# A change to a kernel

A Trainium2 kernel in Tile for eight cores. Each change is traced through the code before it is run; then its result is given, and at the end why.

## The inputs

From the reference program:

~~~python
kernel_name = 'mk_seq_preln_d1_jaxref_r4_847eed'
~~~

The reference program's inputs, by name, type and shape, before any split over the cores:

~~~text
L0_attn_hidden_states: bfloat16 [4, 1024, 512]
L0_attn_attn_norm_w: bfloat16 [512]
L0_attn_q_w: bfloat16 [512, 512]
L0_attn_k_w: bfloat16 [512, 512]
L0_attn_v_w: bfloat16 [512, 1024]
L0_attn_g_w: bfloat16 [512, 1024]
L0_attn_o_w: bfloat16 [1024, 512]
L0_attn_gnorm_w: bfloat16 [128]
L0_attn_mlp_norm_w: bfloat16 [512]
L0_attn_gate_w: bfloat16 [512, 2816]
L0_attn_down_w: bfloat16 [1408, 512]
L0_ffn_w_gate: bfloat16 [512, 2048]
L0_ffn_w_up: bfloat16 [512, 2048]
L0_ffn_w_down: bfloat16 [2048, 512]
~~~

## The kernel

This version passes the check below.

~~~python
import ml_dtypes
import numpy as np
from concourse import bass, mybir
from concourse.libnrt import (
    PhysicalAddress,
    get_dma_mask_from_physical,
    logical_to_physical_core_id,
)
F = mybir.ActivationFunctionType
A = mybir.AluOpType
BF = mybir.dt.bfloat16
F32 = mybir.dt.float32
U16 = mybir.dt.uint16
POOL, SP = mybir.EngineType.Pool, mybir.EngineType.SP
MANUAL = {mybir.EngineType.PE, mybir.EngineType.DVE, mybir.EngineType.Activation}
ORDERED = MANUAL | {POOL}
GROUP = [list(range(8))]
bf16 = ml_dtypes.bfloat16
D, H, DK, DV, T, INTER, FF = 512, 8, 64, 128, 512, 1408, 2048
def input_shard_spec():
    return {"L0_attn_hidden_states": (("core_a", "core_b"), "hbm", None)}
def _peer(arm, r):
    ph = logical_to_physical_core_id(
        arm.logical - arm.logical % 8 + r, arm.node_id_4, trn_type="TRN2"
    )
    return PhysicalAddress.from_phys(ph), get_dma_mask_from_physical(arm.pa.phys, ph)
def _inbound(arm, r):
    ph = logical_to_physical_core_id(
        arm.logical - arm.logical % 8 + r, arm.node_id_4, trn_type="TRN2"
    )
    return bin(get_dma_mask_from_physical(ph, arm.pa.phys)).count("1")
def _tables():
    gamma = 1.0 - 2.0 ** (-5.0 - np.arange(H))
    inv = 1.0 / 10000.0 ** (np.arange(0, DK, 2) / DK)
    p = np.arange(128)
    sgn = np.where(p % 64 < 32, -1.0, 1.0)
    rqs, rks, epss = [], [], []
    for half in range(2):
        t = np.arange(T) + T * half
        ang = t[None, :] * inv[p % 32][:, None]
        cos, sin = np.cos(ang), np.sin(ang) * sgn[:, None]
        rqs.append(np.stack([cos, sin], 1) * DK**-0.5)
        rk = np.zeros((128, 4, 2, T))
        for ft in range(4):
            g = gamma[2 * ft + p // 64][:, None] ** (T - t[None, :].astype(np.float64))
            rk[:, ft, 0] = cos * g
            rk[:, ft, 1] = sin * g
        rks.append(rk)
        ii = (np.arange(4)[None, :] * 128 + p[:, None]).astype(np.float64) + T * half
        epss.append(1e-6 * gamma[None, None, :] ** (2.0 * (T - ii[:, :, None])))
    perm = np.zeros((128, 128))
    perm[p, p ^ 32] = 1.0
    caus = (p[None, :] >= p[:, None]).astype(np.float64)
    return (
        np.concatenate(rqs).reshape(256, 1024).astype(bf16),
        np.concatenate(rks).reshape(256, 4096).astype(bf16),
        np.concatenate([np.eye(128), perm, caus], 1).astype(bf16),
        np.concatenate(epss).reshape(256, 32).astype(np.float32),
    )
def kernel(tc, ins, outs):
    nc = tc.nc
    g = {k[3:]: v for k, v in ins.items()}
    x_in, out = g["attn_hidden_states"], outs[0]
    rq_np, rk_np, mats_np, eps_np = _tables()
    rq_d = nc.inline_tensor(rq_np, name="rope_q")
    rk_d = nc.inline_tensor(rk_np, name="rope_k")
    mats_d = nc.inline_tensor(mats_np, name="mats")
    eps_d = nc.inline_tensor(eps_np, name="epst")
    def load(dst, src):
        nc.sync.dma_start(out=dst, in_=src)
    def wview(name):
        return g[name].rearrange("(k p) n -> p k n", p=128)
    with (
        tc.sbuf_pool(name="keep", bufs=1) as kp,
        tc.psum_pool(name="ps", bufs=8) as pp,
    ):
        def psum(dt=F32):
            return pp.tile([128, 512 if dt == F32 else 1024], dt, name="ps", tag="ps")
        warm = kp.tile([128, T], BF, name="warm")
        nc.vector.memset(warm[:], 0.0)
        x = kp.tile([128, 4, D], BF, name="x")
        xs = x_in[0].rearrange("(t p) d -> p t d", p=128)
        mats = kp.tile([128, 384], BF, name="mats_s")
        ident, perm, caus = mats[:, 0:128], mats[:, 128:256], mats[:, 256:384]
        nwa = kp.tile([4, 128], BF, name="nwa")
        nwb = kp.tile([5, 128], BF, name="nwb")
        load(x[:, 0], xs[:, 0])
        load(x[:, 1], xs[:, 1])
        load(mats[:, 0:256], mats_d[:, 0:256])
        load(nwa[:], g["attn_attn_norm_w"].rearrange("(a p) -> a p", p=128))
        epst = kp.tile([128, 4, 8], F32, name="epst_s")
        mhalf = kp.tile([128, 16], F32, name="mhalf")
        nc.vector.memset(mhalf[:], -0.5)
        xp = kp.tile([128, 4, D], F32, name="xp")
        r = kp.tile([128, 4, D], F32, name="r")
        hmT = kp.tile([128, 4, T], BF, name="hmT")
        act = kp.tile([128, 11, T], BF, name="act")
        gate_w = kp.tile([128, 4, 2 * INTER], BF, name="gate_w")
        down_w = kp.tile([128, 11, D], BF, name="down_w")
        wn = kp.tile([128, 16], F32, name="wn")
        V = nc.vector
        ts4 = [slice(t * 128, t * 128 + 128) for t in range(4)]
        def transpose4(dst_ps, src):
            for kt in range(src.shape[-1] // 128):
                nc.tensor.transpose(dst_ps[:, ts(kt)], src[:, ts(kt)], ident)
        def rsqrt(dst, src, eps):
            nc.gpsimd.tensor_scalar(dst, src, eps, None, A.add)
            nc.gpsimd.tensor_tensor(dst, dst, mhalf[:, 0 : dst.shape[-1]], A.pow)
        def ts(i):
            return slice(i * 128, i * 128 + 128)
        def quad(ap_):
            return ap_.rearrange("p (a b) -> p a b", a=4)
        def mlp(ft, lo, hi):
            pg, pu = psum(), psum()
            n = hi - lo
            for dst, off in ((pg, 0), (pu, INTER)):
                for kt in range(4):
                    nc.tensor.matmul(
                        dst[:, 0:n], lhsT=gate_w[:, kt, off + ft * 128 : off + ft * 128 + 128],
                        rhs=hmT[:, kt, lo:hi], start=(kt == 0), stop=(kt == 3),
                    )
            sg = kp.tile([128, T], BF, name="sg", bufs=3)
            nc.scalar.activation(sg[:, 0:n], pg[:, 0:n], F.Silu)
            V.tensor_tensor(act[:, ft, lo:hi], pu[:, 0:n], sg[:, 0:n], A.mult)
        with (
            tc.sbuf_pool(name="attn", bufs=1) as ap,
            tc.manual_schedule(engines=ORDERED),
        ):
            k_w = ap.tile([128, 4, D], BF, name="k_w")
            q_w = ap.tile([128, 4, D], BF, name="q_w")
            v_w = ap.tile([128, 4, 2 * D], BF, name="v_w")
            g_w = ap.tile([128, 4, 2 * D], BF, name="g_w")
            rk = ap.tile([128, 4, 2, T], BF, name="rk")
            rq = ap.tile([128, 2, T], BF, name="rq")
            o_w = ap.tile([128, 8, D], BF, name="o_w")
            load(k_w[:], wview("attn_k_w"))
            load(v_w[:, :, 0:512], wview("attn_v_w")[:, :, 0:512])
            load(x[:, 2], xs[:, 2])
            load(x[:, 3], xs[:, 3])
            load(v_w[:, :, 512:1024], wview("attn_v_w")[:, :, 512:1024])
            load(nwb[0:4, :], g["attn_mlp_norm_w"].rearrange("(a p) -> a p", p=128))
            load(nwb[4:5, :], g["attn_gnorm_w"].rearrange("(a p) -> a p", p=128))
            rows = bass.ds((nc.sync.partition_id() % 2) * 128, 128)
            load(rk[:], rk_d[rows, :].rearrange("p (a b c) -> p a b c", a=4, b=2))
            load(q_w[:], wview("attn_q_w"))
            load(rq[:], rq_d[rows, :].rearrange("p (b c) -> p b c", b=2))
            load(mats[:, 256:384], mats_d[:, 256:384])
            load(g_w[:], wview("attn_g_w"))
            load(epst[:], eps_d[rows, :].rearrange("p (a b) -> p a b", a=4))
            load(o_w[:], wview("attn_o_w"))
            wps = psum()
            def warmup(n, cols):
                for _ in range(n):
                    nc.tensor.matmul(
                        wps[:, 0:cols], lhsT=warm[:, 0:128], rhs=warm[:, 0:cols],
                        start=True, stop=True,
                    )
            mv = ap.tile([128, 4, 2], F32, name="mv")
            sd = ap.tile([128, 4], F32, name="sd")
            rs0 = ap.tile([128, 4], F32, name="rs0")
            r1 = ap.tile([128, 4], F32, name="r1")
            nm = ap.tile([128, 4], F32, name="nm")
            hT3 = ap.tile([128, 3, T], BF, name="hT3")
            hT1 = ap.tile([128, T], BF, name="hT1")
            hT = [hT3[:, k] for k in range(3)] + [hT1[:]]
            sts, xh0 = {}, {}
            def bns(tt):
                sts[tt] = ap.tile([128, 6], F32, name="st", bufs=4)
                V.bn_stats(sts[tt][:], x[:, tt])
            def aggr(tt):
                one = slice(tt, tt + 1)
                V.bn_aggr(mv[:, tt], sts[tt][:])
                V.tensor_scalar(
                    sd[:, one], mv[:, tt, 1:2], 1.0 + 1e-6, 1e-11, A.mult, A.add
                )
                nc.scalar.activation(sd[:, one], sd[:, one], F.Sqrt)
            def normed(tt):
                one = slice(tt, tt + 1)
                V.reciprocal(rs0[:, one], sd[:, one])
                scaled(tt)
            def scaled(tt):
                xh = ap.tile([128, D], BF, name="xh", bufs=4)
                V.tensor_scalar(
                    xh[:], x[:, tt], mv[:, tt, 0:1], rs0[:, tt : tt + 1],
                    A.subtract, A.mult,
                )
                xh0[tt] = xh
            def pool_scale(tt):
                one = slice(tt, tt + 1)
                V.bn_aggr(mv[:, tt], sts[tt][:])
                nc.gpsimd.tensor_scalar(
                    sd[:, one], mv[:, tt, 1:2], 1.0 + 1e-6, 1e-11, A.mult, A.add
                )
                nc.gpsimd.tensor_tensor(rs0[:, one], sd[:, one], mhalf[:, 0:1], A.pow)
            def xtr(tt):
                pt, p1 = psum(BF), psum(BF)
                for kt in range(4):
                    dst = p1[:, 0:128] if kt == 3 else pt[:, ts(kt)]
                    nc.tensor.transpose(dst, xh0[tt][:, ts(kt)], ident)
                xh0[tt] = pt, p1
            def evac(tt):
                pt, p1 = xh0[tt]
                if tt < 2:
                    nc.scalar.activation(
                        hT1[:, ts(tt)], p1[:, 0:128], F.Copy, scale=w1[:, 3:4]
                    )
                else:
                    V.tensor_scalar(hT1[:, ts(tt)], p1[:, 0:128], w1[:, 3:4], None, A.mult)
                V.tensor_tensor(
                    hT3[:, :, ts(tt)], quad(pt[:, 0:512])[:, 0:3],
                    w1[:, 0:3].unsqueeze(2).broadcast_to([128, 3, 128]), A.mult,
                )
            kr = ap.tile([128, 4, T], BF, name="kr")
            qr = ap.tile([128, 4, T], BF, name="qr")
            v = ap.tile([128, 4, 2 * D], BF, name="v")
            gs = ap.tile([128, 4, 2 * D], BF, name="gs")
            raws = {}
            def proj(w, ft, key, lo, hi):
                p1 = psum()
                n = hi - lo
                for kt in range(4):
                    nc.tensor.matmul(
                        p1[:, 0:n], lhsT=w[:, kt, ts(ft)], rhs=hT[kt][:, lo:hi],
                        start=(kt == 0), stop=(kt == 3),
                    )
                if key not in raws:
                    raws[key] = ap.tile([128, T], BF, name="raw", bufs=5)
                nc.scalar.activation(raws[key][:, lo:hi], p1[:, 0:n], F.Copy)
            def swap(key):
                raw = raws[key]
                sw = ap.tile([128, T], BF, name="sw", bufs=3)
                for b in range(4):
                    c = b ^ 1
                    nc.gpsimd.tensor_copy(
                        sw[b * 32 : b * 32 + 32], raw[c * 32 : c * 32 + 32]
                    )
                raws["s", key] = sw
            def pswap(key):
                p2 = psum()
                nc.tensor.matmul(p2[:], lhsT=perm, rhs=raws[key][:], start=True, stop=True)
                raws["s", key] = p2
            def rope(key, res, ft, cs, sn):
                raw, sw = raws.pop(key), raws.pop(("s", key))
                t1 = ap.tile([128, T], BF, name="t1", bufs=3)
                t2 = ap.tile([128, T], BF, name="t2", bufs=3)
                V.tensor_tensor(t1[:], raw[:], cs, A.mult)
                V.tensor_tensor(t2[:], sw[:], sn, A.mult)
                V.tensor_tensor(res[:, ft], t1[:], t2[:], A.add)
            def krope(ft):
                rope(("k", ft), kr, ft, rk[:, ft, 0], rk[:, ft, 1])
            def qrope(ft):
                rope(("q", ft), qr, ft, rq[:, 0], rq[:, 1])
            def tokproj(w, dst, fn, tt, hf):
                p1 = psum()
                cols = slice(hf * 512, hf * 512 + 512)
                for kt in range(4):
                    nc.tensor.matmul(
                        p1[:], lhsT=hT[kt][:, ts(tt)], rhs=w[:, kt, cols],
                        start=(kt == 0), stop=(kt == 3),
                    )
                nc.scalar.activation(dst[:, tt, cols], p1[:], fn)
            snap = []
            for i in range(4):
                s = ap.tile([128, 4, 256], BF, name=f"snap{i}")
                nc.gpsimd.memset(s[:], 0.0)
                snap.append(s)
            recv = ap.tile([128, 4, 256], BF, name="recv")
            nc.gpsimd.memset(recv[:], 0.0)
            kT = ap.tile([128, 4, D], BF, name="kT")
            U = []
            def state(tt):
                if not U:
                    U.extend([psum(), psum()])
                for pr in range(4):
                    nc.tensor.matmul(
                        U[pr // 2][:, (pr % 2) * 256 : (pr % 2) * 256 + 256],
                        lhsT=kT[:, tt, ts(pr)],
                        rhs=v[:, tt, pr * 256 : pr * 256 + 256],
                        start=(tt == 0 and pr % 2 == 0), stop=(tt == 3),
                        skip_group_check=True,
                    )
                for u in range(2):
                    uv = U[u][:].rearrange("p (a b) -> p a b", a=2)
                    for hh in range(2):
                        rows = slice(hh * 64, hh * 64 + 64)
                        dst, src = snap[tt][rows, u * 2 : u * 2 + 2, ts(hh)], uv[rows, :, ts(hh)]
                        if u and tt < 3:
                            V.tensor_copy(dst, src)
                        else:
                            nc.scalar.activation(dst, src, F.Copy)
            def ktrans_ft(tt):
                pt = psum(BF)
                for ft in range(4):
                    nc.tensor.transpose(pt[:, ts(ft)], kr[:, ft, ts(tt)], ident)
                V.tensor_copy(kT[:, tt], pt[:, 0:512])
            def gp(i):
                tokproj(g_w, gs, F.Silu, i // 2, i % 2)
            def vp(i):
                tokproj(v_w, v, F.Copy, i // 2, i % 2)
            def kp_(ft, lo, hi):
                proj(k_w, ft, ("k", ft), lo, hi)
            def qp(ft):
                proj(q_w, ft, ("q", ft), 0, T)
            def shift():
                nc.gpsimd.tensor_tensor(nm[:], mv[:, :, 0], r1[:], A.mult)
                nc.gpsimd.tensor_scalar(nm[:], nm[:], -1.0, None, A.mult)
            def base(c):
                one = slice(c, c + 1)
                nc.scalar.activation(
                    xp[:, c], x[:, c], F.Identity, scale=r1[:, one], bias=nm[:, one]
                )
            bns(0)
            aggr(0)
            warmup(8, 512)
            pw = psum(BF)
            nc.tensor.transpose(pw[:, 0:4], nwa[:], ident[0:4, 0:4])
            w1, w2, wgn = wn[:, 0:4], wn[:, 4:8], wn[:, 8:9]
            warmup(1, 128)
            normed(0)
            xtr(0)
            V.tensor_copy(w1, pw[:, 0:4])
            bns(1)
            evac(0)
            aggr(1)
            normed(1)
            warmup(1, 512)
            for ft in range(4):
                kp_(ft, 0, 128)
            with tc.collective(
                replica_groups=GROUP, shared_outs=[recv[:]], sems=1,
                alternate_barrier_sems=True,
            ) as cc:
                xtr(1)
                evac(1)
                vp(0)
                bns(2)
                pool_scale(2)
                bns(3)
                pool_scale(3)
                scaled(2)
                for ft in range(4):
                    kp_(ft, 128, 256)
                scaled(3)
                rsqrt(r1[:], mv[:, :, 1], 1e-5)
                shift()
                vp(2)
                nc.scalar.activation(sd[:, 2:3], sd[:, 0:1], F.Silu)
                xtr(2)
                evac(2)
                vp(1)
                xtr(3)
                pw2 = psum(BF)
                nc.tensor.transpose(pw2[:, 0:5], nwb[:], ident[0:5, 0:5])
                evac(3)
                V.tensor_copy(wn[:, 4:9], pw2[:, 0:5])
                vp(3)
                kp_(0, 256, 512)
                kp_(1, 256, 512)
                swap(("k", 1))
                kp_(2, 256, 512)
                pswap(("k", 0))
                krope(0)
                kp_(3, 256, 512)
                pswap(("k", 2))
                krope(2)
                vp(4)
                swap(("k", 3))
                base(0)
                krope(1)
                krope(3)
                vp(5)
                vp(6)
                vp(7)
                ktrans_ft(0)
                ktrans_ft(1)
                qp(0)
                swap(("q", 0))
                state(0)
                ktrans_ft(2)
                qp(1)
                swap(("q", 1))
                state(1)
                ktrans_ft(3)
                qrope(0)
                qp(2)
                swap(("q", 2))
                state(2)
                qrope(1)
                qp(3)
                state(3)
                for arm in tc.SwitchCoreId([POOL], n=128):
                    me = arm.logical % 8
                    if me % 2 == 0:
                        pa, mask = _peer(arm, me + 1)
                        cc.remote_dma(
                            recv[:].rearrange("p a b -> p (a b)"),
                            snap[3][:].rearrange("p a b -> p (a b)"),
                            remote_sem=cc.sems[0],
                            pid=pa.pnc, routing_id=pa.rid, dma_engine_mask=mask,
                        )
                    else:
                        cc.wait_entry_barrier(synchronizes=[recv[:]])
                        cc.wait_inc(
                            cc.sems[0], _inbound(arm, me - 1), acquire=[recv[:]]
                        )
            nc.gpsimd.memset(gate_w[:, 0, 0:1], 0.0)
            nc.gpsimd.memset(down_w[:, 0, 0:1], 0.0)
            load(gate_w[:], wview("attn_gate_w"))
            load(down_w[:], wview("attn_down_w"))
            Tc = [recv]
            def carry(c):
                s = ap.tile([128, 4, 256], BF, name=f"Tc{c}")
                eng = V if c == 3 else nc.gpsimd
                eng.tensor_tensor(s[:], snap[c - 1][:], recv[:], A.add)
                Tc.append(s)
            scs, pos, ogs = {}, {}, {}
            def scores(c):
                sc = ap.tile([128, 2, 4, 128], BF, name="sc", bufs=4)
                for par in range(2):
                    p1 = psum()
                    rows = slice(par * 64, par * 64 + 64)
                    for i in range(4):
                        nc.tensor.matmul(
                            p1[:, ts(i)], lhsT=kr[rows, i, ts(c)],
                            rhs=qr[rows, i, ts(c)], start=True, stop=True,
                        )
                    V.tensor_tensor(
                        sc[:, par], quad(p1[:]),
                        caus.unsqueeze(1).broadcast_to([128, 4, 128]), A.mult,
                    )
                scs[c] = sc
            def attend(c):
                sc = scs.pop(c)
                for u in range(2):
                    p1 = psum()
                    for i in range(4):
                        h = u * 4 + i
                        nc.tensor.matmul(
                            p1[:, ts(i)], lhsT=sc[:, h % 2, h // 2], rhs=v[:, c, ts(h)],
                            start=(i == 0), stop=False, skip_group_check=True,
                        )
                    for b in range(2):
                        pr = u * 2 + b
                        nc.tensor.matmul(
                            p1[:, b * 256 : b * 256 + 256],
                            lhsT=qr[:, pr, ts(c)], rhs=Tc[c][:, pr],
                            start=False, stop=True, skip_group_check=True,
                        )
                    pos[c, u] = p1
            def squares(c, u):
                ss = ap.tile([128, 4], F32, name="ss", bufs=6)
                rs = ap.tile([128, 4], F32, name="rs", bufs=6)
                for i in range(4):
                    jk = ap.tile([128, 128], BF, name="jk", bufs=2)
                    nc.scalar.activation(
                        jk[:], pos[c, u][:, ts(i)], F.Square, scale=DV**-0.5,
                        accum_out=ss[:, i : i + 1],
                    )
                nc.gpsimd.tensor_tensor(
                    ss[:], ss[:], epst[:, c, u * 4 : u * 4 + 4], A.add
                )
                nc.gpsimd.tensor_tensor(rs[:], ss[:], mhalf[:, 0:4], A.pow)
                rss[c, u] = rs
            rss = {}
            def ogate(c, u):
                if u == 0:
                    ogs[c] = ap.tile([128, 2 * D], BF, name="og", bufs=2)
                rs, p1 = rss.pop((c, u)), pos.pop((c, u))
                for i in range(4):
                    h = u * 4 + i
                    V.scalar_tensor_tensor(
                        ogs[c][:, ts(h)], p1[:, ts(i)], rs[:, i : i + 1],
                        gs[:, c, ts(h)], A.mult, A.mult,
                    )
            oTs, ops_, hms = {}, {}, {}
            def otrans(c, us=(0, 1)):
                if c not in oTs:
                    pt = psum(BF)
                    p1 = psum(BF)[:, 0:512] if c == 3 else pt[:, 512:1024]
                    oTs[c] = (pt[:, 0:512], p1), [
                        ap.tile([128, 4, 128], BF, name=f"oT{u}", bufs=3)
                        for u in range(2)
                    ]
                for u in us:
                    transpose4(oTs[c][0][u], ogs[c][:, u * 512 : u * 512 + 512])
            def half(t, u):
                return t[u][:].rearrange("p a b -> p (a b)")
            def oTa(c):
                pts, oT = oTs[c]
                nc.scalar.activation(half(oT, 0), pts[0], F.Copy, scale=wgn)
            def oTb(c):
                pts, oT = oTs[c]
                V.tensor_scalar(half(oT, 1), pts[1], wgn, None, A.mult)
            def oproj(c, us=(0, 1)):
                if 0 in us:
                    ops_[c] = psum()
                for h in (u * 4 + i for u in us for i in range(4)):
                    nc.tensor.matmul(
                        ops_[c][:], lhsT=oTs[c][1][h // 4][:, h % 4], rhs=o_w[:, h],
                        start=(h == 0), stop=(h == 7),
                    )
            def resid(c):
                V.tensor_tensor(r[:, c], ops_.pop(c)[:], xp[:, c], A.add)
            def rsq(c):
                jk2 = ap.tile([128, D], BF, name="jk2")
                s2 = ap.tile([128, 3], F32, name="s2", bufs=4)
                nc.scalar.activation(
                    jk2[:], r[:, c], F.Square, scale=D**-0.5, accum_out=s2[:, 0:1]
                )
                rsqrt(s2[:, 1:2], s2[:, 0:1], 1e-6)
                rss[c] = s2
            def hmid(c):
                hm = ap.tile([128, D], BF, name="hm", bufs=2)
                V.tensor_scalar(hm[:], r[:, c], rss.pop(c)[:, 1:2], None, A.mult)
                hms[c] = hm
            def htrans(c):
                pt = psum(BF)
                transpose4(pt, hms.pop(c))
                V.tensor_tensor(
                    hmT[:, :, ts(c)], quad(pt[:, 0:512]),
                    w2.unsqueeze(2).broadcast_to([128, 4, 128]), A.mult,
                )
                nc.gpsimd.tensor_tensor(r[:, c], r[:, c], x[:, c], A.add)
            gp(0)
            pswap(("q", 3))
            qrope(3)
            gp(1)
            qrope(2)
            gp(2)
            carry(1)
            carry(2)
            scores(0)
            scores(1)
            gp(3)
            attend(0)
            squares(0, 0)
            squares(0, 1)
            attend(1)
            squares(1, 0)
            squares(1, 1)
            scores(2)
            gp(4)
            ogate(0, 0)
            gp(5)
            ogate(0, 1)
            carry(3)
            attend(2)
            squares(2, 0)
            squares(2, 1)
            scores(3)
            ogate(1, 0)
            gp(6)
            otrans(0)
            oTa(0)
            oTb(0)
            ogate(1, 1)
            attend(3)
            squares(3, 0)
            squares(3, 1)
            base(1)
            ogate(2, 0)
            oproj(0)
            otrans(1)
            oTa(1)
            ogate(2, 1)
            oTb(1)
            gp(7)
            resid(0)
            otrans(2)
            oTa(2)
            oTb(2)
            rsq(0)
            ogate(3, 0)
            oproj(1)
            resid(1)
            rsq(1)
            base(2)
            hmid(0)
            oproj(2, [0])
            otrans(3, [0])
            oTa(3)
            ogate(3, 1)
            oproj(2, [1])
            hmid(1)
            otrans(3, [1])
            oTb(3)
            htrans(0)
            oproj(3, [0])
            htrans(1)
            oproj(3, [1])
            resid(2)
            rsq(2)
            base(3)
            hmid(2)
            resid(3)
            rsq(3)
            mlp(0, 0, 256)
            mlp(1, 0, 256)
            htrans(2)
            hmid(3)
            mlp(2, 0, 256)
            mlp(3, 0, 256)
            mlp(4, 0, 256)
            htrans(3)
            for ft in range(5, 11):
                mlp(ft, 0, 256)
            for ft in range(11):
                mlp(ft, 256, 512)
        with (
            tc.sbuf_pool(name="ffn", bufs=1, reuse_waits="tile") as fp,
            tc.manual_schedule(engines=MANUAL),
        ):
            parts = [(0, 0, 512), (1, 0, 512)]
            parts += [(tt, lo, lo + 256) for tt in (2, 3) for lo in (0, 256)]
            every = [
                fp.tile([128, 8, hi - lo], BF, name=f"every{i}")
                for i, (tt, lo, hi) in enumerate(parts)
            ]
            h2T = fp.tile([128, 4, T], BF, name="h2T")
            wg = fp.tile([128, 4, FF], BF, name="wg")
            wu = fp.tile([128, 4, FF], BF, name="wu")
            wd = fp.tile([128, 4, 4, D], BF, name="wd")
            load(wg[:], wview("ffn_w_gate"))
            load(wu[:], wview("ffn_w_up"))
            load(
                wd[:],
                g["ffn_w_down"].rearrange("(b p q) n -> p b q n", p=128, q=4),
            )
            xhs = {}
            def mdown(tt, *mid):
                p1 = psum()
                for ft in range(11):
                    if ft == 4:
                        for fn, arg in mid:
                            fn(arg)
                    nc.tensor.matmul(
                        p1[:], lhsT=act[:, ft, ts(tt)], rhs=down_w[:, ft],
                        start=(ft == 0), stop=(ft == 10),
                    )
                V.tensor_tensor(r[:, tt], p1[:], r[:, tt], A.add)
                st = fp.tile([128, 6], F32, name="st2", bufs=2)
                mv2 = fp.tile([128, 4], F32, name="mv2", bufs=4)
                V.bn_stats(st[:], r[:, tt])
                V.bn_aggr(mv2[:, 0:2], st[:])
                rsqrt(mv2[:, 3:4], mv2[:, 1:2], 1e-5)
                xh = fp.tile([128, D], BF, name="xh2", bufs=2)
                V.tensor_scalar(
                    xh[:], r[:, tt], mv2[:, 0:1], mv2[:, 3:4], A.subtract, A.mult
                )
                xhs[tt] = xh
            def xtrans(tt):
                pt = psum(BF)
                transpose4(pt, xhs.pop(tt))
                nc.scalar.activation(h2T[:, :, ts(tt)], quad(pt[:, 0:512]), F.Copy)
            wgv = wg[:].rearrange("p k (b n q) -> p k b q n", b=4, q=4)
            wuv = wu[:].rearrange("p k (b n q) -> p k b q n", b=4, q=4)
            hhs, hss = {}, {}
            def gateup(gb, q, lo, hi):
                n = hi - lo
                w = 256 // n
                if q == 0:
                    hhs[gb, lo] = (
                        fp.tile([128, 4, 256], BF, name="hh", bufs=3),
                        fp.tile([128, 4, 256], BF, name="a", bufs=3),
                    )
                hh, a = (t_[:, q : q + w, 0:n] for t_ in hhs[gb, lo])
                pg, pu = psum(), psum()
                for dst, wv in ((pg, wgv), (pu, wuv)):
                    for i in range(w):
                        for kt in range(4):
                            nc.tensor.matmul(
                                dst[:, i * n : i * n + n],
                                lhsT=wv[:, kt, gb, q + i], rhs=h2T[:, kt, lo:hi],
                                start=(i == 0 and kt == 0), stop=(kt == 3),
                                skip_group_check=True,
                            )
                sg = kp.tile([128, T], BF, name="sg", bufs=3)
                nc.scalar.activation(sg[:, 0:256], pg[:, 0:256], F.Silu)
                def grp(t_):
                    return t_[:, 0:256].rearrange("p (i t) -> p i t", i=w)
                def mult():
                    V.tensor_tensor(hh, grp(pu), grp(sg), A.mult)
                def mag():
                    nc.scalar.activation(a, hh, F.Abs)
                return mult, mag
            def flip(dst, src):
                nc.scalar.activation(dst, src, F.Copy, scale=-1.0, bias=1.0)
            def sparsify(gb, lo, hi, eng):
                hh, a = hhs.pop((gb, lo))
                n = hi - lo
                sl = slice(0, n)
                def tmp(name, *shape, bufs=2):
                    return fp.tile([128, *shape, 256], BF, name=name, bufs=bufs)[..., sl]
                hs = fp.tile([128, 4, 256], BF, name="hs", bufs=6)
                for tt in range(lo // 128, hi // 128):
                    hss[gb, tt] = hs[:, :, tt * 128 - lo : tt * 128 - lo + 128]
                av = a[:].rearrange("p (i j) t -> p i j t", j=2)[:, :, :, sl]
                mx, mn, g2 = tmp("mx", 2), tmp("mn", 2), tmp("g2", 2, 2)
                dd, D2 = tmp("dd", 2, bufs=1), tmp("D2", 2)
                kpm = tmp("kpm", 2, 2)
                V.tensor_tensor(mx, av[:, :, 0], av[:, :, 1], A.max)
                V.tensor_tensor(mn, av[:, :, 0], av[:, :, 1], A.min)
                V.tensor_tensor(g2[:, :, 1], av[:, :, 0], av[:, :, 1], A.is_ge)
                flip(g2[:, :, 0], g2[:, :, 1])
                yield
                V.tensor_tensor(dd[:, 0], mn[:, 0], mx[:, 1], A.is_ge)
                V.tensor_tensor(dd[:, 1], mn[:, 1], mx[:, 0], A.is_gt)
                V.tensor_tensor(D2, dd, dd[:, ::-1], A.subtract)
                yield
                V.tensor_tensor(
                    kpm, D2.unsqueeze(2).broadcast_to([128, 2, 2, n]), g2, A.is_ge
                )
                yield
                eng.tensor_tensor(
                    hs[:, :, sl], hh[:, :, sl], kpm.rearrange("p i j t -> p (i j) t"),
                    A.mult,
                )
            def sparsify_last(gb, lo, hi):
                hh, a = (t_[:, :, 0 : hi - lo] for t_ in hhs[gb, lo])
                n = hi - lo
                def tmp(name, *shape, bufs=2):
                    return fp.tile([128, *shape, 256], BF, name=name, bufs=bufs)[..., 0:n]
                hs = hss[gb, lo // 128] = tmp("hs", 4, bufs=6)
                mx, mn, g2 = tmp("mx", 2), tmp("mn", 2), tmp("g2", 2, 2)
                dd, D2 = tmp("dd", 2, bufs=1), tmp("D2", 2)
                kpm = tmp("kpm", 2, 2)
                def comp(dst, i, op):
                    V.tensor_tensor(dst, a[:, 2 * i], a[:, 2 * i + 1], op)
                def compare(i):
                    comp(mx[:, i], i, A.max)
                    comp(mn[:, i], i, A.min)
                    comp(g2[:, i, 1], i, A.is_ge)
                    flip(g2[:, i, 0], g2[:, i, 1])
                compare(0)
                yield
                V.tensor_scalar(
                    a[:, 2:4].bitcast(U16), hh[:, 2:4].bitcast(U16), 0x7FFF, None,
                    A.bitwise_and,
                )
                compare(1)
                V.tensor_tensor(dd[:, 0], mn[:, 0], mx[:, 1], A.is_ge)
                V.tensor_tensor(dd[:, 1], mn[:, 1], mx[:, 0], A.is_gt)
                V.tensor_tensor(D2, dd, dd[:, ::-1], A.subtract)
                for i in range(2):
                    V.tensor_tensor(
                        kpm[:, i], D2[:, i].unsqueeze(1).broadcast_to([128, 2, n]),
                        g2[:, i], A.is_ge,
                    )
                for i in range(2):
                    pr = slice(2 * i, 2 * i + 2)
                    V.tensor_tensor(hs[:, pr], hh[:, pr], kpm[:, i], A.mult)
            pd = {}
            def down(gb, tt, halves=((0, 512),)):
                for lo, hi in halves:
                    key = tt, lo
                    if key not in pd:
                        pd[key] = psum()
                    for q in range(4):
                        nc.tensor.matmul(
                            pd[key][:, 0 : hi - lo],
                            lhsT=hss[gb, tt][:, q], rhs=wd[:, gb, q, lo:hi],
                            start=(gb == 0 and q == 0), stop=(gb == 3 and q == 3),
                            skip_group_check=True,
                        )
            mdown(0)
            mdown(1)
            mdown(2)
            mdown(3, (xtrans, 0), (xtrans, 1))
            mags = []
            def flush():
                while mags:
                    mags.pop()()
            def unit(gb, lo, hi, sparse, after=None, dense=0, eng=V, lag=False):
                steps = iter(sparse or ())
                for q in range(0, 4, 256 // (hi - lo)):
                    mult, mag = gateup(gb, q, lo, hi)
                    if dense != 2:
                        next(steps, None)
                    mult()
                    flush()
                    mags.append(mag)
                    if dense:
                        for _ in range(dense % 2 + dense // 2 * 2):
                            next(steps, None)
                    for fn, *args in (after or {}).get(q, ()):
                        fn(*args)
                if not lag:
                    flush()
                return sparsify(gb, lo, hi, eng)
            def finish(cc, i):
                tt, lo, hi = parts[i]
                ob = every[i][:, 0]
                acc = pd[tt, lo][:, 0 : hi - lo]
                if i > 3:
                    V.tensor_tensor(ob, acc, r[:, tt, lo:hi], A.add)
                else:
                    raw = fp.tile([128, 512], F32, name="raw", bufs=2)[:, 0 : hi - lo]
                    nc.scalar.activation(raw, acc, F.Copy)
                    nc.gpsimd.tensor_tensor(ob, raw, r[:, tt, lo:hi], A.add)
                for arm in tc.SwitchCoreId([POOL, SP], n=128):
                    me = arm.logical % 8
                    if me:
                        pa, mask = _peer(arm, 0)
                        cc.remote_dma(
                            every[i][:, me], ob, remote_sem=cc.sems[i],
                            pid=pa.pnc, routing_id=pa.rid, dma_engine_mask=mask,
                            local_sem=cc.sems[6],
                        )
                    else:
                        if i == 0:
                            cc.wait_entry_barrier(synchronizes=[])
                        cc.wait_inc(
                            cc.sems[i], sum(_inbound(arm, q) for q in range(1, 8)),
                            acquire=[every[i][:]],
                        )
                        nc.sync.dma_start(
                            out=out.rearrange("b (s c p) d -> p (b s) c d", s=2, p=128)[
                                :, :, tt, lo:hi
                            ],
                            in_=every[i][:],
                        )
            sp = unit(0, 0, 256, None)
            for e in every:
                nc.gpsimd.memset(e[:], 0.0)
            xtrans(2)
            xtrans(3)
            with tc.collective(
                replica_groups=GROUP, shared_outs=[e[:] for e in every], sems=7,
                alternate_barrier_sems=True,
            ) as cc:
                def pair(gb, tt):
                    return {1: [(down, gb, tt)], 3: [(down, gb, tt + 1)]}
                sp = unit(1, 0, 256, sp)
                sp = unit(2, 0, 256, sp, pair(0, 0))
                sp = unit(3, 0, 256, sp, pair(1, 0))
                kw = dict(dense=1)
                sp = unit(0, 256, 384, sp, {2: [(down, 2, 0)]}, **kw)
                sp = unit(1, 256, 384, sp, {2: [(down, 2, 1)]}, **kw)
                cuts = [c[1:] for c in parts[4:]]
                sp = unit(2, 256, 384, sp, {2: [(down, 3, 0)]}, **kw)
                sp = unit(3, 256, 384, sp, {0: [(finish, cc, 0)], 2: [(down, 3, 1)]}, **kw)
                sp = unit(
                    0, 384, 512, sp, {0: [(finish, cc, 1)], 2: [(down, 0, 2, cuts)]}, **kw
                )
                sp = unit(1, 384, 512, sp, {2: [(down, 1, 2, cuts)]}, **kw)
                sp = unit(
                    2, 384, 512, sp, {2: [(down, 2, 2, cuts)]}, eng=nc.gpsimd, **kw
                )
                mult, mag = gateup(3, 0, 384, 512)
                last = sparsify_last(3, 384, 512)
                next(sp)
                mult()
                mag()
                next(sp)
                next(sp)
                mult, _ = gateup(3, 2, 384, 512)
                down(3, 2, cuts)
                finish(cc, 2)
                next(sp, None)
                next(last)
                mult()
                finish(cc, 3)
                down(0, 3, cuts)
                down(1, 3, cuts)
                for _ in last:
                    pass
                for i, cut in enumerate(cuts):
                    down(2, 3, [cut])
                    down(3, 3, [cut])
                    finish(cc, 4 + i)
                for arm in tc.SwitchCoreId([POOL], n=128):
                    if arm.logical % 8:
                        _, mask = _peer(arm, 0)
                        cc.wait_inc(
                            cc.sems[6], bin(mask).count("1") * len(parts),
                            acquire_for_writing=[e[:, 0] for e in every],
                            block_collective=True,
                        )
~~~

## The check

Each version is built for the chip and then run in the instruction-level simulator with its race detector on. The run must end, and the outputs must be finite and agree with the reference within bounds. A version can fail by a data race, a semaphore race, a deadlock, NaN or inf, wrong values, a read of memory that it has not written, or a refusal by the build. The simulator fills memory that was never written with NaN and refuses most reads of bytes that still belong to an earlier tile. Tile gives a tile its slot at its first write; tiles of one tag take their slots in the order in which the code first writes them, while other ready work may be reordered; a deadlock over slots is found when the kernel is built. The race detector takes semaphore waits and drains, with what follows from them, as order. Queue order serves between TensorE's matmuls and transposes, except in the row-tile case below; on another engine it does not order a compute instruction's write after an earlier compute instruction's read, whatever the distance. It also counts as data races, when nothing orders them, two engines on one PSUM bank and 32-partition quadrant, reads included; two matmuls from different row tiles of one tiling mode into one bank and quadrant; and two Pool instructions in which different Q7 cores both read or both write the same 16 partitions, the cores being counted from each operand's start partition. A wait on an engine's compute instruction covers its earlier compute instructions. Most reads of SBUF or PSUM bytes last written under another tensor's name are refused, padding included.

## Change 1, to the kernel above

~~~diff
--- before.py
+++ after.py
@@ -259,35 +259,25 @@
                         start=(kt == 0), stop=(kt == 3),
                     )
                 nc.scalar.activation(dst[:, tt, cols], p1[:], fn)
-            snap = []
-            for i in range(4):
-                s = ap.tile([128, 4, 256], BF, name=f"snap{i}")
-                nc.gpsimd.memset(s[:], 0.0)
-                snap.append(s)
-            recv = ap.tile([128, 4, 256], BF, name="recv")
+            snap = [ap.tile([128, 512], BF, name=f"snap{i}") for i in range(4)]
+            recv = ap.tile([128, 512], BF, name="recv")
             nc.gpsimd.memset(recv[:], 0.0)
             kT = ap.tile([128, 4, D], BF, name="kT")
             U = []
             def state(tt):
-                if not U:
-                    U.extend([psum(), psum()])
-                for pr in range(4):
+                U.append(psum())
+                for h in range(8):
+                    rows = slice(h % 2 * 64, h % 2 * 64 + 64)
                     nc.tensor.matmul(
-                        U[pr // 2][:, (pr % 2) * 256 : (pr % 2) * 256 + 256],
-                        lhsT=kT[:, tt, ts(pr)],
-                        rhs=v[:, tt, pr * 256 : pr * 256 + 256],
-                        start=(tt == 0 and pr % 2 == 0), stop=(tt == 3),
-                        skip_group_check=True,
-                    )
-                for u in range(2):
-                    uv = U[u][:].rearrange("p (a b) -> p a b", a=2)
-                    for hh in range(2):
-                        rows = slice(hh * 64, hh * 64 + 64)
-                        dst, src = snap[tt][rows, u * 2 : u * 2 + 2, ts(hh)], uv[rows, :, ts(hh)]
-                        if u and tt < 3:
-                            V.tensor_copy(dst, src)
-                        else:
-                            nc.scalar.activation(dst, src, F.Copy)
+                        U[tt][rows, ts(h // 2)],
+                        lhsT=kT[:, tt, h * 64 : h * 64 + 64], rhs=v[:, tt, ts(h)],
+                        start=True, stop=True,
+                    )
+            def prefix(tt):
+                if tt:
+                    V.tensor_tensor(snap[tt][:], U[tt][:], snap[tt - 1][:], A.add)
+                else:
+                    nc.scalar.activation(snap[0][:], U[0][:], F.Copy)
             def ktrans_ft(tt):
                 pt = psum(BF)
                 for ft in range(4):
@@ -369,32 +359,29 @@
                 krope(1)
                 krope(3)
                 vp(5)
+                qp(0)
+                swap(("q", 0))
                 vp(6)
                 vp(7)
-                ktrans_ft(0)
-                ktrans_ft(1)
-                qp(0)
-                swap(("q", 0))
-                state(0)
-                ktrans_ft(2)
                 qp(1)
                 swap(("q", 1))
-                state(1)
-                ktrans_ft(3)
-                qrope(0)
+                for tt in range(4):
+                    ktrans_ft(tt)
                 qp(2)
                 swap(("q", 2))
-                state(2)
+                qrope(0)
                 qrope(1)
+                for tt in range(4):
+                    state(tt)
+                    prefix(tt)
                 qp(3)
-                state(3)
                 for arm in tc.SwitchCoreId([POOL], n=128):
                     me = arm.logical % 8
                     if me % 2 == 0:
                         pa, mask = _peer(arm, me + 1)
                         cc.remote_dma(
-                            recv[:].rearrange("p a b -> p (a b)"),
-                            snap[3][:].rearrange("p a b -> p (a b)"),
+                            recv[:],
+                            snap[3][:],
                             remote_sem=cc.sems[0],
                             pid=pa.pnc, routing_id=pa.rid, dma_engine_mask=mask,
                         )
@@ -409,9 +396,8 @@
             load(down_w[:], wview("attn_down_w"))
             Tc = [recv]
             def carry(c):
-                s = ap.tile([128, 4, 256], BF, name=f"Tc{c}")
-                eng = V if c == 3 else nc.gpsimd
-                eng.tensor_tensor(s[:], snap[c - 1][:], recv[:], A.add)
+                s = ap.tile([128, 512], BF, name=f"Tc{c}")
+                nc.gpsimd.tensor_tensor(s[:], snap[c - 1][:], recv[:], A.add)
                 Tc.append(s)
             scs, pos, ogs = {}, {}, {}
             def scores(c):
@@ -429,24 +415,23 @@
                         caus.unsqueeze(1).broadcast_to([128, 4, 128]), A.mult,
                     )
                 scs[c] = sc
+            def cross(c):
+                ps = pos[c, 0], pos[c, 1] = psum(), psum()
+                for h in (0, 5, 2, 7, 4, 1, 6, 3):
+                    rows = slice(h % 2 * 64, h % 2 * 64 + 64)
+                    nc.tensor.matmul(
+                        ps[h // 4][:, ts(h % 4)], lhsT=qr[rows, h // 2, ts(c)],
+                        rhs=Tc[c][rows, ts(h // 2)],
+                        start=(h in (0, 5)), stop=False, skip_group_check=True,
+                    )
             def attend(c):
                 sc = scs.pop(c)
-                for u in range(2):
-                    p1 = psum()
-                    for i in range(4):
-                        h = u * 4 + i
-                        nc.tensor.matmul(
-                            p1[:, ts(i)], lhsT=sc[:, h % 2, h // 2], rhs=v[:, c, ts(h)],
-                            start=(i == 0), stop=False, skip_group_check=True,
-                        )
-                    for b in range(2):
-                        pr = u * 2 + b
-                        nc.tensor.matmul(
-                            p1[:, b * 256 : b * 256 + 256],
-                            lhsT=qr[:, pr, ts(c)], rhs=Tc[c][:, pr],
-                            start=False, stop=True, skip_group_check=True,
-                        )
-                    pos[c, u] = p1
+                for h in range(8):
+                    nc.tensor.matmul(
+                        pos[c, h // 4][:, ts(h % 4)],
+                        lhsT=sc[:, h % 2, h // 2], rhs=v[:, c, ts(h)],
+                        start=False, stop=True, skip_group_check=True,
+                    )
             def squares(c, u):
                 ss = ap.tile([128, 4], F32, name="ss", bufs=6)
                 rs = ap.tile([128, 4], F32, name="rs", bufs=6)
@@ -529,27 +514,31 @@
             gp(2)
             carry(1)
             carry(2)
+            carry(3)
             scores(0)
             scores(1)
             gp(3)
+            cross(0)
+            cross(1)
             attend(0)
             squares(0, 0)
             squares(0, 1)
             attend(1)
             squares(1, 0)
             squares(1, 1)
-            scores(2)
             gp(4)
             ogate(0, 0)
             gp(5)
             ogate(0, 1)
-            carry(3)
+            scores(2)
+            cross(2)
+            gp(6)
             attend(2)
             squares(2, 0)
             squares(2, 1)
+            ogate(1, 0)
             scores(3)
-            ogate(1, 0)
-            gp(6)
+            cross(3)
             otrans(0)
             oTa(0)
             oTb(0)
@@ -574,11 +563,11 @@
             oproj(1)
             resid(1)
             rsq(1)
-            base(2)
             hmid(0)
             oproj(2, [0])
             otrans(3, [0])
             oTa(3)
+            base(2)
             ogate(3, 1)
             oproj(2, [1])
             hmid(1)
@@ -586,9 +575,9 @@
             oTb(3)
             htrans(0)
             oproj(3, [0])
+            resid(2)
             htrans(1)
             oproj(3, [1])
-            resid(2)
             rsq(2)
             base(3)
             hmid(2)
~~~

### Trace

1. Hunks in diff order, with what each touches:
- `snap` and `recv` shrink from [128,4,256] to [128,512] bf16. The four `snap` memsets go, and the `recv` memset stays.
- `state` takes one PSUM tile per `tt` and issues eight matmuls with 64 output partitions each. A new `prefix` does the evacuation and running sum.
- In the collective block, `qp(0)` and `qp(1)` move earlier, the four `ktrans_ft` run together, and then `state`/`prefix` run four times. The `remote_dma` operands become plain 2-D.
- `carry` uses 512 columns and always runs on Pool.
- A new `cross(c)` issues eight matmuls on 64-row operands into two PSUM tiles. `attend` accumulates on top of them.
- Call order changes: `carry(3)` early, `cross` calls added, `scores(2)`, `scores(3)`, `gp(6)`, `base(2)` and `resid(2)` moved.

2. Are all bytes of `snap` written now that the memsets are gone? In `state`, head h writes `U[tt][rows, ts(h // 2)]`, with rows 0-63 for even h and 64-127 for odd h. h=0: rows 0-63, columns 0-127. h=1: rows 64-127, columns 0-127. h=7: rows 64-127, columns 384-511. All 128×512 fp32 words of the bank are covered. `prefix(0)` copies the whole `U[0][:]`, and `prefix(1..3)` writes the whole `snap[tt][:]`. No unwritten byte remains.

3. Does `start=True` on every `state` matmul damage other heads? The Trainium skill's PSUM page says `first_mm` clears bits, not data, over the bank × the written quadrants. Each head is one complete matmul over K=128, so nothing later accumulates. h=0 and h=2 share quadrants 0-1 but use other columns, and their data survives.

4. Do the `state` matmuls race each other? `lhsT=kT[:, tt, h * 64 : h * 64 + 64]` has 128 partitions, so all use the full row span. Even and odd heads are column tiles into different quadrants, and heads of equal parity are the same tile. Queue order serves here.

5. Is the running sum right? Before, U accumulated over tt in PSUM. Now `U[tt]` is the block's own kᵀv and `prefix(tt)` adds `snap[tt - 1]`. Trip 0: snap0=U0. Trip 1: snap1=U1+snap0. Trip 3: snap3=U3+snap2. The meaning is that of the old `snap[tt]`, with extra bf16 rounding. The operands are one PSUM input and one SBUF input on VectorE, which is legal. `snap[0]` comes from ScalarE and is read by VectorE; Tile supplies that wait.

6. Layout of the consumers: head h sits at rows of parity h%2, columns `ts(h // 2)`. `cross` reads `Tc[c][rows, ts(h // 2)]` with `qr[rows, h // 2, ts(c)]`, where the pair h//2 and half h%2 match how `qr` holds two heads per 128 features. The mapping is consistent. The dropped zero blocks contributed nothing.

7. Ring tags. `raw` has 5 slots for k0..k3,q0; q1 needs a k slot, and all kropes are issued before `qp(0)`. `sw` has 3: k1,k3,q0; q1 takes k1's slot after `krope(1)`, and q2 takes k3's after `krope(3)`. Both are free without waiting on later work.

8. PSUM slots. Around `cross(0)`, `cross(1)`: four tiles are held, and `gp(4)`, `gp(5)` take one each and return them. `ogate(0,1)` frees pos[0] before `scores(2)`. At `cross(3)`: pos[1,1], two of pos[2], and the two new ones make five. `scores(3)` adds at most two transient ones, so eight slots suffice from a free pool. No cycle shows.

9. Flags in `cross`/`attend`. The order is 0,5,2,7,4,1,6,3. `ps[0]` gets h=0 first with start, and `ps[1]` gets h=5 first with start. Each start writes all 128 output partitions, clearing the bank's bits in four quadrants. Later heads find clear bits and overwrite their 128 columns. `attend` with `start=False` then adds. The values are right if the matmuls run in sequence.

10. Do the `cross` matmuls run in sequence? The operands start at partition 0 or 64 and span 64 rows, with 128 output partitions. Even heads are therefore the upper row tile and odd heads the lower one, in one tiling mode. Writes per bank:
- `ps[0]`: h=0 and h=2 (row tile 0), then h=1 and h=3 (row tile 64).
- `ps[1]`: h=5 and h=7 (row tile 64), then h=4 and h=6 (row tile 0).

All write all four quadrants. The first half of the order alternates banks so that neighbours differ: 0→ps0, 5→ps1, 2→ps0, 7→ps1. The next one is h=4 into `ps[1]` from row tile 0, immediately after h=7 into `ps[1]` from row tile 64. Likewise h=2 and then h=1 meet in `ps[0]`.

11. Does anything order h=7 before h=4? Both are TensorE instructions issued back to back from one loop. No other engine reads `ps[1]` between them, so no semaphore wait arises, and Tile leaves two TensorE instructions to queue order. The Trainium skill's PSUM page states that different row tiles may not access one bank at the same time, that software must synchronise them, and that the collision raises an error or gives silently wrong sums. Its TensorE page has matmuls on distinct row groups running concurrently, starting about 4 ns apart. In-order completion does not prevent that overlap. The check also excludes queue order across row tiles. The different columns (`ts(3)` against `ts(0)`) do not help, since the conflict is per bank and quadrant. This suspicion does not close.

12. Comparison with `scores`: it also uses 64-row operands, but `p1 = psum()` sits inside `for par in range(2)`, so each row tile has its own bank. `cross` is the one place that shares a bank. `attend` after `cross` uses K=128, another tiling mode, and is not this case.

13. Remaining places. `carry(3)` on Pool reads `snap[2]` and `recv`, both in SBUF, with the same partitions for every operand. The `remote_dma` source and destination are both [128,512] bf16, and `recv` keeps its memset. `base(2)` still precedes `resid(2)`, and `resid(2)` precedes `rsq(2)`; `oproj(2, [1])` precedes `resid(2)`. These close.

14. Weighing: build rules, space, slots and values show no fault. The row-tile sharing of one PSUM bank in `cross(0)` (h=7 then h=4, h=2 then h=1) is present on every schedule and recurs for each c. The forecast is a data race reported on PSUM at the first `cross`.

Verdict before the run: it fails with a data race (chance of passing: 8 in 100).

### Result

The version failed with a data race.

~~~text
concourse.bass_interp.WorkerRaceCondition: Worker process crashed during simulation: 3 (exit code 1), 4 (exit code 1), 5 (exit code 1)
Worker 3 raised bass_rust.PsumBankConflict: PSUM bank conflict (core 2): PE WRITE(ps_796) and the earlier PE WRITE(ps_796) both use PSUM bank 3, partitions 0-31, and nothing orders them: the earlier instruction is PE instruction #422 and engine PE is only synchronized with PE instructions through #366. PSUM collision: two Tensor Engine matmuls from different row tiles (stationary operands at SBUF partitions 64 and 0, tiling mode 64x128) write the same PSUM bank quadrant (partitions 0-127 and 0-127) without ordering. The PE array runs different row tiles of one tiling mode concurrently; on trn2 [cut]
Prior Instruction I-800 :  PE Matmult out=[dt.float32@ps_796_set+384:[[512, 128], [1, 128]]] in=[dt.bfloat16@recv_164_set+33152:[[512, 64], [1, 128]], dt.bfloat16@qr_157_set+132608:[[2048, 64], [1, 128]]] start_tensor_calc=False stop_tensor_calc=False tile_size=(64, 128) tile_position=(64, 0) ldweights=False  layer=timed_kernel
Current Instruction I-801 :  PE Matmult out=[dt.float32@ps_796_set:[[512, 128], [1, 128]]] in=[dt.bfloat16@recv_164_set+256:[[512, 64], [1, 128]], dt.bfloat16@qr_157_set+1024:[[2048, 64], [1, 128]]] start_tensor_calc=False stop_tensor_calc=False tile_size=(64, 128) tile_position=(0, 0) ldweights=False  layer=timed_kernel
Prior Instruction Traceback:
File "kernel.py", line 521, in kernel
cross(0)
File "kernel.py", line 422, in cross
nc.tensor.matmul(
Current Instruction Traceback:
File "kernel.py", line 521, in tile_own_77d47
~~~

## Trying a fix

Steps 10 and 11 found it: I-800 is `h=7`, stationary rows from 64, column offset 384; I-801 is `h=4`, rows from 0, offset 0, both in `ps_796`, which is `ps[1]`. Each parity needs its own bank, as in `scores`, and the consumers need matching head order.

~~~diff
--- before.py
+++ after.py
@@ -48,5 +48,6 @@
         rks.append(rk)
         ii = (np.arange(4)[None, :] * 128 + p[:, None]).astype(np.float64) + T * half
-        epss.append(1e-6 * gamma[None, None, :] ** (2.0 * (T - ii[:, :, None])))
+        gh = gamma.reshape(4, 2).T.reshape(1, 1, 8)
+        epss.append(1e-6 * gh ** (2.0 * (T - ii[:, :, None])))
     perm = np.zeros((128, 128))
     perm[p, p ^ 32] = 1.0
@@ -418,10 +419,10 @@
             def cross(c):
                 ps = pos[c, 0], pos[c, 1] = psum(), psum()
-                for h in (0, 5, 2, 7, 4, 1, 6, 3):
+                for h in range(8):
                     rows = slice(h % 2 * 64, h % 2 * 64 + 64)
                     nc.tensor.matmul(
-                        ps[h // 4][:, ts(h % 4)], lhsT=qr[rows, h // 2, ts(c)],
+                        ps[h % 2][:, ts(h // 2)], lhsT=qr[rows, h // 2, ts(c)],
                         rhs=Tc[c][rows, ts(h // 2)],
-                        start=(h in (0, 5)), stop=False, skip_group_check=True,
+                        start=(h < 2), stop=False, skip_group_check=True,
                     )
             def attend(c):
@@ -429,5 +430,5 @@
                 for h in range(8):
                     nc.tensor.matmul(
-                        pos[c, h // 4][:, ts(h % 4)],
+                        pos[c, h % 2][:, ts(h // 2)],
                         lhsT=sc[:, h % 2, h // 2], rhs=v[:, c, ts(h)],
                         start=False, stop=True, skip_group_check=True,
@@ -453,7 +454,7 @@
                 rs, p1 = rss.pop((c, u)), pos.pop((c, u))
                 for i in range(4):
-                    h = u * 4 + i
+                    h = 2 * i + u
                     V.scalar_tensor_tensor(
-                        ogs[c][:, ts(h)], p1[:, ts(i)], rs[:, i : i + 1],
+                        ogs[c][:, ts(u * 4 + i)], p1[:, ts(i)], rs[:, i : i + 1],
                         gs[:, c, ts(h)], A.mult, A.mult,
                     )
@@ -482,5 +483,6 @@
                 for h in (u * 4 + i for u in us for i in range(4)):
                     nc.tensor.matmul(
-                        ops_[c][:], lhsT=oTs[c][1][h // 4][:, h % 4], rhs=o_w[:, h],
+                        ops_[c][:], lhsT=oTs[c][1][h // 4][:, h % 4],
+                        rhs=o_w[:, 2 * (h % 4) + h // 4],
                         start=(h == 0), stop=(h == 7),
                     )
~~~

Each `cross` bank now receives one row tile, and its first head alone clears the bits. `epst`, `gs`, `ogs` and `o_w` follow the order 0,2,4,6,1,3,5,7. `ogate(c, 0)` now needs both gate halves of its block; even `gp(7)` precedes `ogate(3, 0)`. Tile counts do not change. The remaining risks are a missed head permutation, the extra bf16 rounding, or a later fault that the stop at `cross(0)` hid; these weigh little. Chance of passing: 88 in 100.

The patched version passed the check.

The run confirms the patch, though the patched version was not run on a chip. It cures the fault: each `cross` bank receives one row tile, and no wait is added. It gives up no part of the change; `ogate(c, 0)` now waits for both gate halves of its block. The permutations of `epst`, `gs`, `ogs` and `o_w` passed together, and no run tested one alone. The code shows no other place to mend.

## Why change 1 failed

The rule is in the message, and the Trainium skill's PSUM page states it too: different row tiles may not access one PSUM bank at the same time, and software must order them. Before the change, the cross term read `qr[:, pr, ts(c)]` and `Tc[c][:, pr]` over all 128 partitions, with zeros in the unused blocks, so the cross term had no second row tile. No order of the eight heads avoids the fault while the bank goes by `h // 4` and the row tile by parity. The fault is not only the simulator's: that page measured error 1004 for such pairs at four or more fp32 columns, and here there are 128. This kernel was not run on a chip.

The trace in hindsight. The forecast was right. Step 11 decided it, with the bank and row-tile lists of step 10, which recount correctly. Step 9 left the values conditional, "if the matmuls run in sequence", and nothing makes them do so. Step 12's contrast holds, and the patched version gives `cross` the same separation by parity. The second pair, h=2 then h=1 in `ps[0]`, was not reached in the failing run, but follows from the same lines. The pass bears out that the build, slot and value questions closed in the trace hid no second fault that the check reports.

To carry over. When full-row matmuls are split into matmuls on 64 partitions, list for each PSUM bank the start partitions of the operands that write it. Two different row tiles of one tiling mode that write one bank and quadrant need an ordering wait or an explicit drain between them, or separate banks or quadrants, even when their columns are disjoint. If the banks are regrouped, carry the new head order through every consumer.
